# A change to a kernel

A Trainium2 kernel in Tile. Each change is traced through the code before it is run; then its result is given, and at the end why.

## The inputs

From the reference program:

~~~python
kernel_name = 'mk_gnn_ffn_d4_gnn_r16_c24d12'
~~~

The reference program's inputs, by name, type and shape:

~~~text
x: float32 [3125, 256]
src: int32 [53125]
dst: int32 [53125]
edge_attr_64: float32 [53125, 64]
edge_weight: float32 [53125]
L0_gnn_W: float32 [256, 256]
L0_gnn_b: float32 [256]
L0_gnn_a_src: float32 [1, 8, 32]
L0_gnn_a_trg: float32 [1, 8, 32]
L0_ffn_Wr: float32 [256, 8]
L0_ffn_br: float32 [8]
L0_ffn_W1: float32 [8, 256, 512]
L0_ffn_b1: float32 [8, 512]
L0_ffn_W2: float32 [8, 512, 256]
L0_ffn_b2: float32 [8, 256]
L0_ffn_gamma: float32 [256]
L0_ffn_beta: float32 [256]
L1_gnn_weight: float32 [256, 256]
L1_ffn_router_w1: float32 [256, 128]
L1_ffn_router_b1: float32 [128]
L1_ffn_router_w2: float32 [128, 6]
L1_ffn_router_b2: float32 [6]
L1_ffn_expert_w1: float32 [6, 256, 256]
L1_ffn_expert_b1: float32 [6, 256]
L1_ffn_expert_w2: float32 [6, 256, 256]
L1_ffn_expert_b2: float32 [6, 256]
L1_ffn_expert_w3: float32 [6, 256, 256]
L1_ffn_expert_b3: float32 [6, 256]
L2_gnn_W1: float32 [256, 256]
L2_gnn_b1: float32 [256]
L2_gnn_W2: float32 [256, 256]
L2_gnn_b2: float32 [256]
L2_gnn_W3: float32 [256, 256]
L2_gnn_b3: float32 [256]
L2_ffn_router_w: float32 [32, 256]
L2_ffn_router_b: float32 [32]
L2_ffn_W1: float32 [32, 256, 64]
L2_ffn_b1: float32 [32, 64]
L2_ffn_W2: float32 [32, 64, 256]
L2_ffn_b2: float32 [32, 256]
L3_gnn_W1: float32 [320, 256]
L3_gnn_b1: float32 [256]
L3_gnn_W2: float32 [256, 256]
L3_gnn_b2: float32 [256]
L3_gnn_Wg: float32 [320, 256]
L3_gnn_bg: float32 [256]
L3_gnn_gamma: float32 [256]
L3_gnn_beta: float32 [256]
L3_ffn_gamma: float32 [256]
L3_ffn_beta: float32 [256]
L3_ffn_Wr: float32 [256, 8]
L3_ffn_br: float32 [8]
L3_ffn_W1: float32 [8, 256, 512]
L3_ffn_b1: float32 [8, 512]
L3_ffn_W2: float32 [8, 512, 256]
L3_ffn_b2: float32 [8, 256]
~~~

## The kernel

This version passes the check below. Parts that the changes do not touch are left out, as marked.

~~~python
import itertools
from contextlib import ExitStack, contextmanager
import concourse.bass as bass
import concourse.tile as tile
from concourse import bass_isa, mybir
from concourse._compat import with_exitstack
from concourse.masks import make_identity
F32 = mybir.dt.float32
I32 = mybir.dt.int32
BF16 = mybir.dt.bfloat16
F32R = mybir.dt.float32r
AF = mybir.ActivationFunctionType
ALU = mybir.AluOpType
AX = mybir.AxisListType
P = 128
N = 3125
NB = 25
LAST = N - (NB - 1) * P
NPAD = P * NB
D = 256
KD = D // P
# ... lines 22 to 28 left out
NW = T3 // CW
# ... lines 30 to 34 left out
EPS = 1e-5
GROUPS = [(g, min(4, NB - g)) for g in range(0, NB, 4)]
SLACK = 511
PANEL = P * NB * P
def nodes(b):
    return LAST if b == NB - 1 else P
# ... lines 41 to 43 left out
def gnn_ffn_kernel(ctx: ExitStack, tc: tile.TileContext, a: dict, out: bass.AP):
    nc = tc.nc
    V, S, PE, G = nc.vector, nc.scalar, nc.tensor, nc.gpsimd
    dram = ctx.enter_context(tc.tile_pool(name="dram", bufs=1, space=bass.MemoryType.DRAM))
    keep = ctx.enter_context(tc.tile_pool(name="keep", bufs=1))
# ... lines 49 to 57 left out
    def banks(n, sums=0):
        with ExitStack() as es:
            pools = [es.enter_context(tc.tile_pool(name=f"psum{len(psum)}{i}", bufs=k, space=bass.MemoryType.PSUM))
                     for i, k in enumerate((n, sums)) if k]
            psum.append(pools)
            yield Reuse(pools)
            psum.pop()
    def bank(name):
        return psum[-1][0].tile([P, 512], F32, tag="bank", name=name)
    def sum_bank(name):
        return psum[-1][1].tile([P, 512], F32, tag="sums", name=name)
# ... lines 69 to 77 left out
        nc.sync.dma_start(t, bass.AP(tensor=vec.tensor, offset=vec.offset, ap=[[0, P], [1, n]]))
# ... lines 79 to 86 left out
    xl = keep.tile([P, NB, D], F32, name="xl")
    xT = keep.tile([P, KD, NPAD], F32, name="xT")
# ... lines 89 to 94 left out
    before = keep.tile([P, P], F32, name="before")
    V.memset(before, 1.0)
    G.affine_select(out=before, in_=before, pattern=[[-1, P]], compare_op=ALU.is_gt, fill=0.0, base=0,
                    channel_multiplier=1)
# ... lines 99 to 101 left out
    G.iota(pcol, pattern=[[0, 1]], base=0, channel_multiplier=1, allow_small_or_imprecise_dtypes=True)
    iota_m = keep.tile([P, 32], F32, name="iota_m")
    G.iota(iota_m, pattern=[[1, 32]], base=-64, channel_multiplier=0, allow_small_or_imprecise_dtypes=True)
    src_i = keep.tile([P, T], I32, name="src_i")
    nc.sync.dma_start(src_i, a["src_c"])
    dcol = keep.tile([P, T], F32, name="dcol")
    sidx = keep.tile([P, T], I32, name="sidx")
    dinv = keep.tile([P, NB], F32, name="dinv")
    rows_d = dram.tile([2, EPAD], F32, name="rows_d")
    adj = dram.tile([NB * PANEL + P, 2], F32, name="adj")
    acc0 = [dram.tile([NPAD + P, MW], F32, name=f"acc0_{k}") for k in range(NACC)]
    acc3 = [dram.tile([NPAD + P, D], F32, name=f"acc3_{k}") for k in range(NACC)]
# ... lines 114 to 118 left out
    def same_target(pool, rows, j, t):
        m = pool.tile([P, P], F32, name="same")
        V.tensor_scalar(m, rows[:, j * P : (j + 1) * P], dcol[:, t : t + 1], None, op0=ALU.is_equal)
        return m
    def stats(pool, src, g, n, eps=EPS):
        mv = pool.tile([P, 4, 2], F32, name="mv")
        for i in range(n):
            st = pool.tile([P, 6], F32, name="bnst")
            V.bn_stats(st, src[:, g + i, :])
            V.bn_aggr(mv[:, i, :], st)
        V.tensor_scalar_add(mv[:, :n, 1], mv[:, :n, 1], eps)
        S.activation(mv[:, :n, 1], mv[:, :n, 1], AF.Sqrt)
        V.reciprocal(mv[:, :n, 1], mv[:, :n, 1])
        return mv
    def normed(dst, src, mv, i):
        V.tensor_scalar(dst, src, mv[:, i, 0:1], mv[:, i, 1:2], op0=ALU.subtract, op1=ALU.mult)
    def turn(src, dstT, g, n):
        for k in range(KD):
            p = bank("turn")
# ... lines 138 to 150 stand in the diff
    def softmax(pool, v, nb, e, name):
        m = pool.tile([P, nb], F32, name=f"{name}_m")
        V.tensor_reduce(m, v, axis=AX.X, op=ALU.max)
        o = pool.tile([P, nb, e], F32, name=f"{name}_o")
        V.tensor_tensor(o, v, m[:, :, None].to_broadcast([P, nb, e]), op=ALU.subtract)
        S.activation(o, o, AF.Exp)
        s = pool.tile([P, nb], F32, name=f"{name}_s")
        V.tensor_reduce(s, o, axis=AX.X, op=ALU.add)
# ... lines 159 to 161 left out
    def first_max(pool, v, nb, e, name):
        m = pool.tile([P, nb], F32, name=f"{name}_m")
        V.tensor_reduce(m, v, axis=AX.X, op=ALU.max)
        oh = pool.tile([P, nb, e], F32, name=f"{name}_oh")
        at = iota_m[:, None, :e].to_broadcast([P, nb, e])
        V.tensor_tensor(oh, v, m[:, :, None].to_broadcast([P, nb, e]), op=ALU.is_equal)
        V.tensor_tensor(oh, oh, at, op=ALU.mult)
        i = pool.tile([P, nb], F32, name=f"{name}_i")
        V.tensor_reduce(i, oh, axis=AX.X, op=ALU.min)
        V.tensor_tensor(oh, at, i[:, :, None].to_broadcast([P, nb, e]), op=ALU.is_equal)
        return m, oh
    def top2(pool, v, nb, e, name):
# ... lines 174 to 180 left out
        V.tensor_tensor(w2, m2, m1, op=ALU.subtract)
        S.activation(w2, w2, AF.Exp)
# ... lines 183 to 185 left out
        V.tensor_tensor(w2, w2, w1, op=ALU.mult)
# ... lines 187 to 224 left out
    def gather(dst, table, idx):
        return G.indirect_dma_start(out=dst, out_offset=None, in_=table,
                             in_offset=bass.IndirectOffsetOnAxis(ap=idx, axis=0)).ins
    def scatter_add(table, idx, src):
        return G.indirect_dma_start(out=table, out_offset=bass.IndirectOffsetOnAxis(ap=idx, axis=0), in_=src,
                             in_offset=None, compute_op=ALU.add).ins
# ... lines 231 to 239 left out
        for v, by, to in ((src, float(P - NB * P * P), e), (dst, float(PANEL - P), q)):
# ... lines 241 to 244 left out
        V.tensor_tensor(q, q, dst, op=ALU.add)
        V.tensor_tensor(e, e, q, op=ALU.add)
    def edges_and_gat():
        with ExitStack() as es:
# ... lines 249 to 255 left out
            with tc.tile_pool(name="zeros", bufs=1) as zp:
# ... lines 257 to 283 left out
                with tc.tile_pool(name="proj", bufs=3) as pp:
                    hst = pool.tile([P, 2, NB, HEADS], F32, name="hst")
                    t0_v = t0.rearrange("(b p) d -> p b d", p=P)
                    for b in range(NB):
# ... lines 288 to 292 left out
                        for w, vec in ((0, as_all), (1, at_all)):
                            pr = pp.tile([P, D], F32, name="pr")
                            V.tensor_tensor(pr, hp, vec, op=ALU.mult)
                            V.tensor_reduce(hst[:, w, b, :], pr.rearrange("p (h f) -> p h f", h=HEADS),
                                            axis=AX.X, op=ALU.add)
                for w, t in ((0, hs_d), (1, ht_d)):
                    nc.sync.dma_start(t.rearrange("(b p) h -> p b h", p=P), hst[:, w])
            with tc.tile_pool(name="prep", bufs=2) as pp, tc.tile_pool(name="prep1", bufs=1) as p1:
# ... lines 301 to 339 left out
            with tc.tile_pool(name="attn", bufs=1) as ap:
# ... lines 341 to 359 left out
            with tc.tile_pool(name="msg", bufs=4) as mp, tc.tile_pool(name="msgr", bufs=2) as rp:
# ... lines 361 to 377 left out
        with tc.tile_pool(name="l0end", bufs=3) as pool:
# ... lines 379 to 393 left out
    def ffn0(step=None):
# ... lines 395 to 397 left out
        with tc.tile_pool(name="f0", bufs=1) as pool, tc.tile_pool(name="f0w", bufs=2) as wp:
# ... lines 399 to 437 left out
            for i, (oh, wt) in enumerate(chosen):
# ... lines 439 to 442 left out
                at = pool.tile([P, 1], I32, name=f"at{i}")
# ... lines 444 to 450 left out
            for g, n in GROUPS:
                c = n * P
                hT = wp.tile([P, 2, FB, 512], F32, name="hT")
                for i in range(2):
                    for f in range(FB):
                        hidden(hT[:, i, f, :c], AF.Gelu, [w1[:, i, k, f * P : (f + 1) * P] for k in range(KD)],
                               [xT[:, k, g * P : g * P + c] for k in range(KD)], c, b1c[:, i, f : f + 1])
# ... lines 458 to 460 left out
                for j in range(n):
# ... lines 462 to 466 left out
                    V.tensor_tensor(z[:, j, :], z[:, j, :], xl[:, g + j, :], op=ALU.add)
                    if step:
                        step()
                mv = stats(wp, z, 0, n)
                for j in range(n):
                    normed(z[:, j, :], z[:, j, :], mv, j)
                    V.tensor_tensor(z[:, j, :], z[:, j, :], gamma, op=ALU.mult)
                    V.tensor_tensor(z[:, j, :], z[:, j, :], beta, op=ALU.add)
                    r = nodes(g + j)
                    V.tensor_tensor(x[:r, g + j, :], x[:r, g + j, :], z[:r, j, :], op=ALU.add)
    def gnn1(table=adj, plane=1, step=None):
        norm_x()
        with tc.tile_pool(name="g1", bufs=1) as pool, tc.tile_pool(name="g1p", bufs=3) as pp:
            w = load_k(pool, a["L1_gnn_weight"], D, "w")
            xw = pool.tile([P, NB, D], F32, name="xw")
            for b in range(NB):
                p = bank("xw")
                times(p[:, :D], xT, b, w, slice(0, D))
                move(xw[:, b, :], p[:, :D])
# ... lines 486 to 494 stand in the diff
    def zero_slots(zero):
        w = zero.shape[1] // D * D
        flat = xs.rearrange("(p b) d -> p (b d)", p=P)
# ... lines 498 to 501 left out
    class Stream:
        def __init__(self, steps, blocks=STREAM):
            self.steps, self.left, self.active = steps, list(blocks), []
        def complete(self, b):
            if self.left and b == sum(self.left[0]) - 1:
                self.active.append(self.steps(*self.left.pop(0)))
        def step(self, most=9):
            self.active = [it for i, it in enumerate(self.active) if i >= most or next(it, self) is not self]
        def rest(self, most=9):
            for b in range(NB):
                self.complete(b)
            while self.active:
                self.step(most)
    class Routed:
        def __init__(self, pool, E, k, size, packed, own):
            self.E, self.k, self.size, self.packed, self.own = E, k, size, packed, own
            self.groups = (N * k + E * (size - 1)) // size
            n_routed[0] += 1
            self.name = f"slots{n_routed[0]}"
# ... lines 521 to 524 left out
            self.run_ = pool.tile([P, E], F32, name="run")
            self.base = pool.tile([P, E], F32, name="base")
            V.tensor_scalar(self.base, iota_w[:, :E], float(CAP if own else 0), None, op0=ALU.mult)
            V.tensor_copy(self.run_, self.base)
            self.marks = [pool.tile([P, NB, E], F32, name=f"marks{i}") for i in range(k)]
            self.slot = [pool.tile([P, NB], F32, name=f"slot{i}") for i in range(k)]
            self.sent = [pool.tile([P, NB], I32, name=f"sent{i}") for i in range(k)]
            self.back = [pool.tile([P, NB], I32, name=f"back{i}") for i in range(k)] if own else self.sent
            self.n, self.end, self.excl = (pool.tile([P, E], F32, name=f"groups{i}") for i in range(3))
# ... lines 534 to 539 stand in the diff
                    out=xs, out_offset=bass.IndirectOffsetOnAxis(ap=at[: nodes(b), b : b + 1], axis=0),
                    in_=xl[: nodes(b), b, :], in_offset=None).ins
                tc.declare_no_dep(ins, group=self.name, reason="no two tokens have one slot")
                tc.add_to_no_dep_group(self.name, ins)
        def place(self, pool, g, n):
# ... lines 545 to 553 left out
            for i, w in enumerate((self.all_ones, self.upto)):
                PE.matmul(part(i), w[: nodes(g)], both[: nodes(g)], start=True, stop=True)
# ... lines 556 to 561 left out
            V.tensor_tensor(place, place, part(1), op=ALU.subtract)
            for m, f, at in zip(self.marks, self.slot, self.sent):
                t = pool.tile([P, 4, E], F32, name="here")
                V.tensor_tensor(t[:, :n], place, m[:, g : g + n, :], op=ALU.mult)
                V.tensor_reduce(f[:, g : g + n], t[:, :n], axis=AX.X, op=ALU.add)
                if self.own:
                    V.tensor_copy(at[:, g : g + n], f[:, g : g + n])
            if self.own:
                for b in range(g, g + n):
                    self.send(b)
        def in_groups(self):
            for m, f, at in zip(self.marks, self.slot, self.back):
# ... lines 574 to 576 left out
                V.tensor_copy(at, f)
        def count(self, pool):
# ... lines 579 to 583 left out
            V.tensor_tensor(count, self.run_, self.base, op=ALU.subtract)
# ... lines 585 to 587 left out
            V.tensor_tensor(more, count[:, :, None].to_broadcast([P, E, J]),
                            iota_w[:, None, :J].to_broadcast([P, E, J]), op=ALU.is_gt)
            V.tensor_reduce(self.n, more, axis=AX.X, op=ALU.add)
            V.tensor_tensor_scan(self.end, self.all_ones[:, :E], self.n, 0.0, op0=ALU.mult, op1=ALU.add)
            V.tensor_tensor(self.excl, self.end, self.n, op=ALU.subtract)
            V.scalar_tensor_tensor(self.base, self.excl, float(size), self.base, op0=ALU.mult, op1=ALU.subtract)
            if not self.own:
                self.in_groups()
            V.tensor_tensor(past, iota_w[:, :NG, None].to_broadcast([P, NG, E]),
                            self.end[:, None, :].to_broadcast([P, NG, E]), op=ALU.is_ge)
            V.tensor_reduce(self.owner, past, axis=AX.X, op=ALU.add)
            V.tensor_scalar(self.owner, self.owner, float(E - 1), None, op0=ALU.min)
            V.tensor_scalar(f, self.owner, float(P), pcol, op0=ALU.mult, op1=ALU.add)
            V.tensor_copy(self.rows, f)
            if self.own:
                V.tensor_tensor(past, past, self.n[:, None, :].to_broadcast([P, NG, E]), op=ALU.mult)
                V.tensor_reduce(self.near, past, axis=AX.X, op=ALU.add)
                V.tensor_tensor(self.near, iota_w[:, :NG], self.near, op=ALU.subtract)
                V.tensor_scalar(self.near, self.near, float(CAP // size - 1), float(size // 2), op0=ALU.min,
                                op1=ALU.mult)
                V.scalar_tensor_tensor(f, self.owner, float(CAP // 2), self.near, op0=ALU.mult, op1=ALU.add)
# ... lines 609 to 614 stand in the diff
                y = pool.tile([P, D], F32, name=f"back{i}", bufs=6)
                gather(y[: nodes(b)], ys[: self.groups * self.size, :], at[: nodes(b), b : b + 1])
                out.append(y)
            return out
        def run(self, pool, ahead, stages, compute):
            n = 2 * P // self.size
            rows = "(p j) d -> p j d" if n == 1 else "(j p) d -> p j d"
# ... lines 622 to 624 left out
            def slots(t, s):
                return t[s * 2 * P : (s + 1) * 2 * P, :].rearrange(rows, p=P)
            def bring(s):
                ws[s] = []
                for q in range(s * n, s * n + n):
                    w = pool.tile([P, self.packed.shape[1]], F32, name="packed", bufs=n * (ahead + stages + 1))
                    gather(w, self.packed, self.rows[:, q : q + 1])
                    ws[s].append(w)
            def come(s):
                xg = pool.tile([P, 2, D], F32, name="xg", bufs=ahead + 1)
                if self.own:
                    gather(xg.rearrange("p j d -> p (j d)"), xs.rearrange("(r j) d -> r (j d)", j=2),
                           self.first[:, s : s + 1])
# ... lines 638 to 647 stand in the diff
                    self.send(b)
            for s in range(steps + ahead + stages):
                if s < steps:
# ... lines 651 to 654 left out
                if 0 <= r < steps:
                    xg = loaded.pop(r)
                    p = bank("turn")
# ... lines 658 to 662 left out
                    move(xg_t.rearrange("p k c -> p (k c)"), p)
                    turned[r] = xg_t
                r = s - ahead
# ... lines 666 to 671 stand in the diff
            normed(xl[:, g + i, :], x[:, g + i, :], mv, i)
    def turn_steps(g, n):
        for k in range(KD):
            p = bank("turn")
            for i in range(n):
# ... lines 677 to 688 stand in the diff
            self.weights = [pool.tile([P, NB], F32, name=f"share{i}") for i in range(2)]
        def take(self, pool, lg, g, n, E):
            for i, (m, w) in enumerate(top2(pool, lg, n, E, f"top{n}")):
                V.tensor_copy(self.routed.marks[i][:, g : g + n, :], m)
                V.tensor_copy(self.weights[i][:, g : g + n], w)
    class Experts1:
        E = 6
        def __init__(self, es):
            self.pool = pool = es.enter_context(tc.tile_pool(name="f1", bufs=1))
# ... lines 698 to 701 left out
            self.routed = Routed(pool, self.E, 2, 2 * P, a["L1_ffn_packed"], True)
            self.top = TopTwo(pool, self.routed)
# ... lines 704 to 706 left out
        def steps(self, g, n):
# ... lines 708 to 713 left out
            for k in range(KD):
                PE.matmul(p[:, :c], self.rw1[:, k, :], xT[:, k, g * P : g * P + c], start=(k == 0), stop=(k == KD - 1))
# ... lines 716 to 722 left out
            yield
            lg = wp.tile([P, n, E], F32, name=f"lg{n}")
            V.tensor_tensor(lg, p[:, : n * E].rearrange("p (b e) -> p b e", e=E),
# ... lines 726 to 732 stand in the diff
                    w = w[0]
                    at = 3 * KD * D
                    for i in range(2):
                        h = wp.tile([P, KD, 2 * P], F32, name=f"h{i}")
                        for m in range(KD):
                            hidden(h[:, m, :], AF.Relu,
                                   [w[:, (i * KD + k) * D + m * P : (i * KD + k) * D + (m + 1) * P]
                                    for k in range(KD)], [src[:, k, :] for k in range(KD)], 2 * P, w[:, at : at + 1])
                            at += 1
                        src = h
                        yield
                    p = bank("y")
                    for j in range(2):
                        for k in range(KD):
                            PE.matmul(p[:, j * D : (j + 1) * D], src[:, k, j * P : (j + 1) * P],
                                      w[:, (2 * KD + k) * D : (2 * KD + k + 1) * D], start=(k == 0),
                                      stop=(k == KD - 1))
# ... lines 750 to 756 stand in the diff
            ws = [load_k(pool, a[f"L2_gnn_W{i}_T"], D, f"w{i}") for i in (1, 2, 3)]
            bs = [load(pool, a[f"L2_gnn_b{i}_c"], [P, KD], f"b{i}") for i in (1, 2)]
            b3 = row_to_all(pool, a["L2_gnn_b3"], D, "b3")
            dinv_r = pool.tile([P, NPAD], F32, name="dinv_r")
            for g, n in GROUPS:
# ... lines 762 to 766 left out
            hT = xT
            for layer in range(3):
                for b in range(NB):
# ... lines 770 to 773 left out
                    else:
                        S.mul(src[:, b, :], p[:, :D], dinv[:, b : b + 1])
                if layer < 2:
                    def done(k, g, n, p):
                        cols = slice(g * P, (g + n) * P)
                        z = zp.tile([P, 512], F32, name="z")
                        V.tensor_tensor(z[:, : n * P], p, dinv_r[:, cols], op=ALU.mult)
                        S.activation(xT[:, k, cols], z[:, : n * P], AF.Relu, bias=bs[layer][:, k : k + 1])
                    with tc.tile_pool(name="g2pT", bufs=3) as pp:
                        by_target_T(pp, src, table, 0, done)
                else:
                    def done(b, p):
                        z = zp.tile([P, D], F32, name="z3")
                        V.scalar_tensor_tensor(z, p, dinv[:, b : b + 1], b3, op0=ALU.mult, op1=ALU.add)
                        V.tensor_tensor(x[: nodes(b), b, :], z[: nodes(b)], x[: nodes(b), b, :], op=ALU.add)
                    with tc.tile_pool(name="g2p", bufs=2) as pp:
                        by_target(pp, src, table, 0, done)
    class Experts2:
# ... lines 792 to 816 left out
        def run(self):
            H = self.H
            with tc.tile_pool(name="f2w", bufs=2) as wp:
                hs = []
                for i in range(3):
                    h = self.pool.tile([P, 2, P], F32, name=f"hs{i}")
                    V.memset(h[H : 2 * H], 1.0)
                    hs.append(h)
                self.routed.count(wp)
                turns = itertools.count()
                def compute(src, ws, yg):
                    h = hs[next(turns) % 3]
                    p = bank("hidden")
                    for j, w in enumerate(ws):
                        for k in range(KD):
                            PE.matmul(p[:H, j * P : (j + 1) * P], w[:, k * H : (k + 1) * H],
                                      src[:, k, j * P : (j + 1) * P], start=(k == 0), stop=(k == KD - 1))
                        S.activation(h[:H, j, :], p[:H, j * P : (j + 1) * P], AF.Relu,
                                     bias=w[:H, KD * H + D : KD * H + D + 1])
                    yield
                    p = bank("y")
                    for j, w in enumerate(ws):
                        PE.matmul(p[:, j * D : (j + 1) * D], h[: H + 1, j, :], w[: H + 1, KD * H : KD * H + D],
                                  start=True, stop=True)
                    V.tensor_scalar_max(yg.rearrange("p j d -> p (j d)"), p, 0.0)
                self.routed.run(wp, 5, 2, compute)
                for b in range(NB):
                    y, = self.routed.fetch(wp, b)
                    r = nodes(b)
                    V.tensor_tensor(x[:r, b, :], x[:r, b, :], y[:r], op=ALU.add)
    def gnn3():
        DE = 64
        norm_x()
        table = dram.tile([NPAD, 2 * D], F32, name="t3")
        with tc.tile_pool(name="g3", bufs=1) as pool, tc.tile_pool(name="g3w", bufs=4) as wp, \
                tc.tile_pool(name="g3r", bufs=2) as rp:
# ... lines 853 to 855 left out
            for i, (wn, bn) in enumerate((("L3_gnn_W1", "L3_gnn_b1"), ("L3_gnn_Wg", "L3_gnn_bg"))):
                cols = slice(i * D, (i + 1) * D)
# ... lines 858 to 865 left out
            rows = table.rearrange("(b p) c -> p b c", p=P)
# ... lines 867 to 872 left out
            for c in range(-(-T3 // CT)):
                drow = index_rows(rp, 0, c, "drow3")
                for j0 in range(0, min(CT, T3 - c * CT), 4):
                    t0 = c * CT + j0
                    at = wp.tile([DE, 4 * P], F32, name="at")
# ... lines 878 to 909 left out
            with tc.tile_pool(name="g3e", bufs=2) as ep:
                for g, n in GROUPS:
                    total = sum_tables(ep, acc3, D, g, n)
                    V.tensor_tensor(total[:, :n], total[:, :n], xl[:, g : g + n, :], op=ALU.add)
                    mv = stats(ep, total, 0, n)
# ... lines 915 to 921 left out
    class Experts3:
        E, F = 8, 512
        def __init__(self, es):
            self.pool = pool = es.enter_context(tc.tile_pool(name="f3", bufs=1))
# ... lines 926 to 929 left out
            self.routed = Routed(pool, self.E, 2, 2 * P, a["L3_ffn_packed"], True)
            self.top = TopTwo(pool, self.routed)
# ... lines 932 to 934 left out
        def steps(self, g, n):
# ... lines 936 to 938 left out
            mv = stats(wp, xl, g, n)
            for i in range(n):
                z = xl[:, g + i, :]
                normed(z, z, mv, i)
            yield
            z = xl[:, g : g + n, :]
# ... lines 945 to 950 left out
            for j in range(n):
                times(p[:, j * E : (j + 1) * E], xT, g + j, self.wr, slice(0, E))
            yield
            lg = wp.tile([P, n, E], F32, name=f"lg{n}")
            V.tensor_tensor(lg, p[:, : n * E].rearrange("p (b e) -> p b e", e=E),
# ... lines 956 to 962 stand in the diff
                def compute(src, w, yg):
                    w = w[0]
                    w2, b1 = KD * F, KD * F + FB * D
                    h = wp.tile([P, FB, 2 * P], F32, name="h")
                    for f in range(FB):
                        hidden(h[:, f, :], AF.Gelu, [w[:, k * F + f * P : k * F + (f + 1) * P] for k in range(KD)],
                               [src[:, k, :] for k in range(KD)], 2 * P, w[:, b1 + f : b1 + f + 1])
                    yield
                    p = bank("y")
                    for j in range(2):
                        for f in range(FB):
                            PE.matmul(p[:, j * D : (j + 1) * D], h[:, f, j * P : (j + 1) * P],
                                      w[:, w2 + f * D : w2 + (f + 1) * D], start=(f == 0), stop=(f == FB - 1))
# ... lines 976 to 982 stand in the diff
        with banks(8):
            norm_x()
        table = dram.tile([NPAD, 2 * D], F32, name="t3w")
        with ExitStack() as es:
# ... lines 987 to 989 left out
            ep = work.enter_context(tc.tile_pool(name="v3e", bufs=1))
# ... lines 991 to 993 left out
            for i, (wn, bn) in enumerate((("L3_gnn_W1", "L3_gnn_b1"), ("L3_gnn_Wg", "L3_gnn_bg"))):
                cols = slice(i * D, (i + 1) * D)
                nc.sync.dma_start(wx[:, :, cols], a[wn][:D, :].rearrange("(k p) c -> p k c", p=P))
                nc.sync.dma_start(we[:, cols], a[wn][D:, :])
                v = a[bn]
                nc.sync.dma_start(b_all[:, cols], bass.AP(tensor=v.tensor, offset=v.offset, ap=[[0, P], [1, D]]))
# ... lines 1000 to 1003 left out
            rows = table.rearrange("(b p) c -> p b c", p=P)
            with banks(8):
                for b in range(NB):
                    p = bank("node")
                    times(p, xT, b, wx, slice(0, 2 * D))
                    nd = wp.tile([P, 2, D], F32, name="gate", bufs=4).rearrange("p j d -> p (j d)")
                    V.tensor_tensor(nd, p, b_all, op=ALU.add)
                    nc.sync.dma_start(rows[:, b, :], nd)
            two = lambda ap: ap.rearrange("p (j c) -> p j c", j=2)
            def enter(g):
                at = wp.tile([DE, GT * P], F32, name="at", bufs=4)
                nc.sync.dma_start(at, a["edge_attr_T"][:, g * GT * P : (g + 1) * GT * P])
# ... lines 1016 to 1067 left out
            def finish(g, n):
# ... lines 1069 to 1072 left out
                mv = stats(ep, total, 0, n)
# ... lines 1074 to 1088 left out
            with banks(2) as beside_banks, banks(4, 2):
                entered, ready = {}, {}
                for g in range(T3 // GT + 2):
# ... lines 1092 to 1097 left out
                    if g >= 2:
                        add_up(g - 2, ready.pop(g - 2))
# ... lines 1100 to 1102 left out
    def gnn1_pairs(stream, w, steps):
        norm_x()
        SB = 5
        with tc.tile_pool(name="v1", bufs=1) as pool, tc.tile_pool(name="v1p", bufs=9) as pp, \
                tc.tile_pool(name="v1n", bufs=3) as np_:
            xw = pool.tile([P, NB, D], F32, name="xw")
            scaled = None
            for b in range(NB):
                p = bank("xw")
                times(p[:, :D], xT, b, w, slice(0, D))
                scaled = move(xw[:, b, :], p[:, :D]) or scaled
            view = adj2[: NB * PANEL, :].rearrange("(b p s d) c -> b p s (d c)", b=NB, p=P, s=NB)
            for b in range(NB):
# ... lines 1116 to 1118 left out
                for c in range(0, NB, SB):
                    piece = pp.tile([P, SB, P, 2], F32, name="piece")
                    ins = nc.sync.dma_start(piece.rearrange("p s d c -> p s (d c)"), view[b, :, c : c + SB, :]).ins
                    tc.add_to_no_dep_group("reads", ins)
                    behind(S.copy(number[:, c : c + SB, :], piece[:, :, :, 0]).ins, scaled, "the pieces come late")
# ... lines 1124 to 1127 left out
                        stream.step()
                r = nodes(b)
                V.tensor_tensor(x[:r, b, :], p[:r, :D], x[:r, b, :], op=ALU.add)
                stream.complete(b)
# ... lines 1132 to 1138 stand in the diff
            b3 = row_to_all(pool, a["L2_gnn_b3"], D, "b3")
            src = pool.tile([P, NB, 2, D], F32R, name="src2")
            def products(layer):
                for b in range(NB):
                    p = bank("hw")
                    times(p[:, :D], xT, b, ws[layer], slice(0, D))
                    S.mul(src[:, b, 0, :], p[:, :D], dinv[:, b : b + 1])
                    V.scalar_tensor_tensor(src[:, b, 1, :], p[:, :D], dinv[:, b : b + 1], src[:, b, 0, :].bitcast(F32),
                                           op0=ALU.mult, op1=ALU.subtract)
            SB = 5
            view = adj_n.rearrange("(b p s d) c -> b p s (d c)", b=NB, p=P, s=NB)
            with tc.tile_pool(name="v2pT", bufs=3) as pp:
                dinv_r = xl.rearrange("p b d -> p (b d)")[:, :NPAD]
                for g, n in GROUPS:
# ... lines 1153 to 1157 left out
                for layer in range(2):
                    products(layer)
                    for g, n in GROUPS:
# ... lines 1161 to 1174 left out
                        cols = slice(g * P, (g + n) * P)
# ... lines 1176 to 1180 left out
            with tc.tile_pool(name="v2p", bufs=2) as pp:
# ... lines 1182 to 1205 left out
    SPANS = (12, 9, 7, 4)
# ... lines 1207 to 1234 left out
        nc.sync.dma_start(bass.AP(tensor=adj2.tensor, offset=adj2.offset,
                                  ap=[[2 * (NB * P + 1), P], [2 * (PANEL + P), NB], [1, 1]]), one)
    def behind(ins, other, reason):
        tc.add_manual_dep(ins, other.name,
                          mybir.DependencyInfo(mybir.DependencyClass.NoSync, mybir.DependencyReason.DATA),
                          reason=reason)
    last_gather, last_flush, n_put = [None], [None], [0]
    EARLY = 32
    def put(t):
        n = LAST3 if t == T3 - 1 else P
        ins = G.indirect_dma_start(out=adj2, out_offset=bass.IndirectOffsetOnAxis(ap=pair_i[:n, t : t + 1], axis=0),
                                   in_=both_w[:n, t, :], in_offset=None).ins
        tc.declare_no_dep(ins, group="pairs", reason="no two edges have one entry")
        tc.add_to_no_dep_group("pairs", ins)
        tc.declare_no_dep(ins, group="reads", reason="what was read has no target of this edge")
        n_put[0] += 1
        behind(ins, (last_gather if t < EARLY else last_flush)[0], "behind the attention")
    def pairs(keep1, pool):
        Q, L, HL = T3 // 4, 4 * P, 2 * P
        def row(name, vec, first, n):
# ... lines 1255 to 1263 left out
        V.scalar_tensor_tensor(key, di, float(NPAD), si, op0=ALU.mult, op1=ALU.add)
# ... lines 1265 to 1284 left out
        first = keep1.tile([Q, L], F32, name="pair_f")
        V.tensor_scalar(first, number, 1024.0, None, op0=ALU.is_lt)
        loop = keep1.tile([Q, L], F32, name="pair_l")
        V.tensor_tensor(loop, di[:, mid], si[:, mid], op=ALU.is_equal)
        V.scalar_tensor_tensor(number, number, 1.0, loop, op0=ALU.add, op1=ALU.add)
# ... lines 1290 to 1293 left out
        own = loop
        G.iota(own, pattern=[[1, L]], base=NB * PANEL, channel_multiplier=L, allow_small_or_imprecise_dtypes=True)
        V.tensor_tensor(df, df, own, op=ALU.subtract)
        V.tensor_tensor(df, df, first, op=ALU.mult)
        V.tensor_tensor(df, df, own, op=ALU.add)
        yield
        for v, to in ((df, pair_i), (number, both_w[:, :, 0]), (w, both_w[:, :, 1])):
# ... lines 1301 to 1309 left out
    def gat_windows(zero, one):
# ... lines 1311 to 1313 left out
        with ExitStack() as es:
# ... lines 1315 to 1318 left out
            top = pool.tile([P, NW + 1], F32, name="top")
# ... lines 1320 to 1327 left out
            small = es.enter_context(tc.tile_pool(name="v0s", bufs=3))
            with banks(8):
                norm_x()
                with tc.tile_pool(name="v0p", bufs=1) as wp, tc.tile_pool(name="v0h", bufs=4) as pp:
# ... lines 1332 to 1348 left out
                    rows = table.rearrange("(b p) c -> p b c", p=P)
# ... lines 1350 to 1377 left out
            fixed = es.enter_context(tc.tile_pool(name="v0f", bufs=1, space=bass.MemoryType.PSUM))
# ... lines 1379 to 1382 left out
            weights = fixed.tile([P, 2, P], F32, name="weights")
# ... lines 1384 to 1435 left out
            run = [top[:, NW:]]
            def close(g, c0, n):
# ... lines 1438 to 1441 left out
                scale = small.tile([P, 12], F32, name="scale")
# ... lines 1443 to 1457 left out
                def fold(b, n):
                    part = big.tile([P, 4, MW], F32, name="part0", bufs=2)
                    nc.sync.dma_start(part[:, :n], acc0[g][b * P : (b + n) * P, :].rearrange("(b p) w -> p b w", p=P))
                    at = slice(b, b + n)
# ... lines 1462 to 1478 left out
            first = [sum(SPANS[:i]) for i in range(len(SPANS))]
            zeros = itertools.chain(zero_sums(zero), zero_pairs(zero))
            with tc.tile_pool(name="v0n", bufs=1) as near, banks(3, 2), \
                    tc.tile_pool(name="v0v", bufs=1, space=bass.MemoryType.PSUM) as vals:
# ... lines 1483 to 1512 left out
    iota_w = keep.tile([P, P], F32, name="iota_w")
    G.iota(iota_w, pattern=[[1, P]], base=0, channel_multiplier=0, allow_small_or_imprecise_dtypes=True)
# ... lines 1515 to 1520 left out
    with tc.tile_pool(name="win", bufs=1) as pool, banks(4):
# ... lines 1522 to 1540 left out
        V.tensor_scalar(wrow, low, pcol, None, op0=ALU.add)
# ... lines 1542 to 1549 left out
        V.tensor_scalar(early, early, 12582912.0, 12582912.0, op0=ALU.add, op1=ALU.subtract)
        V.tensor_scalar(early, early, float(P), None, op0=ALU.mult)
        V.tensor_tensor(early, low[:1], early, op=ALU.is_lt)
        off = pool.tile([1, 1], F32, name="off")
        V.tensor_reduce(off, early, axis=AX.X, op=ALU.max)
        later = pool.tile([P, T3], I32, name="later")
        nc.sync.dma_start(later, a["dst_s"])
        again = pool.tile([P, T3], F32, name="again")
        V.tensor_tensor(again, di, later, op=ALU.is_equal)
        met = pool.tile([P, 1], F32, name="met")
        V.tensor_reduce(met, again, axis=AX.X, op=ALU.add)
# ... lines 1561 to 1566 left out
        V.tensor_tensor(both[:, 0:1], both[:, 0:1], both[:, 1:2], op=ALU.subtract)
        V.tensor_tensor(both[:, 0:1], both[:, 0:1], off, op=ALU.subtract)
        V.tensor_scalar(flag, both[:, 0:1], 0.0, None, op0=ALU.max)
    fits = nc.values_load(flag[0:1, 0:1], min_val=0, max_val=NW)
    with tc.If(fits == NW) as cmp, ExitStack() as first_experts:
        both_w = first_experts.enter_context(tc.tile_pool(name="both", bufs=1)).tile([P, T3, 2], F32, name="both_w")
        f1 = Experts1(first_experts)
        w_sums = load_k(f1.pool, a["L1_gnn_weight"], D, "w_sums")
        with tc.tile_pool(name="adj1", bufs=1) as keep1:
            zero = keep1.tile([P, NB * P // 2], F32, name="zero0")
            V.memset(zero, 0.0)
            one = keep1.tile([P, NB], F32, name="one0")
            V.memset(one, 1.0)
            gat_windows(zero, one)
            slots = zero_slots(zero)
            steps = (put(t) for t in range(T3))
            some(steps, (last_chunk(0) + 1) * CW)
            with banks(8):
                ffn0(lambda: some(slots, 1))
        f1.work(first_experts)
# ... lines 1587 to 1593 stand in the diff
            f2.work(es)
            gnn2_split(f2.stream)
            f2.stream.rest()
            f2.run()
        with ExitStack() as es:
# ... lines 1599 to 1608 stand in the diff
                gnn()
                with ExitStack() as es:
                    f = experts(es)
# ... lines 1612 to 1620 stand in the diff
    def columns(v):
        v = v.reshape(*v.shape[:-1], -1, P)
        return np.moveaxis(v, -1, 0)
    src, dst, loops = a.pop("src"), a.pop("dst"), np.arange(N, dtype=np.int32)
# ... lines 1625 to 1641 left out
    weight = a.pop("edge_weight")
    a["weight_n"] = np.pad(weight, (NEAR, T3 * P - NE + NEAR))
    a["weight_c"] = np.concatenate([weight, np.zeros(EPAD - NE, weight.dtype)]).reshape(T, P).T
    attr = a.pop("edge_attr_64")
    a["edge_attr_T"] = np.concatenate([attr, np.zeros((T3 * P - NE, attr.shape[1]), attr.dtype)]).T
    for name in ("L0_ffn_b1", "L2_gnn_b1", "L2_gnn_b2"):
        a[name + "_c"] = columns(a.pop(name))
    def packed(*parts):
        cols = [v.reshape(v.shape[0], -1, P, v.shape[-1]).swapaxes(1, 2).reshape(v.shape[0] * P, -1) for v in parts]
        return np.concatenate(cols, axis=1)
    def every(v):
        return np.repeat(v[:, None, :], P, axis=1)
    def rows(v):
# ... lines 1655 to 1678 left out
~~~

## The check

Each version is built for the chip and then run in the instruction-level simulator with its race detector on. The run must end, and the outputs must be finite and agree with the reference within bounds. A version can fail by a data race, a semaphore race, a deadlock, NaN or inf, wrong values, a read of memory that it has not written, or a refusal by the build. The simulator fills memory that was never written with NaN and refuses most reads of bytes that still belong to an earlier tile. Tile gives a tile its slot at its first write; tiles of one tag take their slots in the order in which the code first writes them, while other ready work may be reordered; a deadlock over slots is found when the kernel is built. The race detector takes semaphore waits and drains, with what follows from them, as order. Queue order serves between TensorE's matmuls and transposes, except in the row-tile case below; on another engine it does not order a compute instruction's write after an earlier compute instruction's read, whatever the distance. It also counts as data races, when nothing orders them, two engines on one PSUM bank and 32-partition quadrant, reads included; two matmuls from different row tiles of one tiling mode into one bank and quadrant; and two Pool instructions in which different Q7 cores both read or both write the same 16 partitions, the cores being counted from each operand's start partition. A wait on an engine's compute instruction covers its earlier compute instructions. Most reads of SBUF or PSUM bytes last written under another tensor's name are refused, padding included.

## Change 1, to the kernel above

~~~diff
--- before.py
+++ after.py
@@ -138,13 +138,15 @@
             for i in range(n):
                 PE.transpose(p[:, i * P : (i + 1) * P], src[:, g + i, k * P : (k + 1) * P], ident)
             move(dstT[:, k, g * P : (g + n) * P], p[:, : n * P])
+    def norm_group(pool, g, n):
+        mv = stats(pool, x, g, n)
+        for i in range(n):
+            normed(xl[:, g + i, :], x[:, g + i, :], mv, i)
+        turn(xl, xT, g, n)
     def norm_x():
         with tc.tile_pool(name="norm", bufs=3) as pool:
             for g, n in GROUPS:
-                mv = stats(pool, x, g, n)
-                for i in range(n):
-                    normed(xl[:, g + i, :], x[:, g + i, :], mv, i)
-                turn(xl, xT, g, n)
+                norm_group(pool, g, n)
     def times(p, lhsT, b, w, cols):
         for k in range(KD):
             PE.matmul(p, lhsT[:, k, b * P : (b + 1) * P], w[:, k, cols], start=(k == 0), stop=(k == KD - 1))
@@ -486,9 +488,14 @@
             by_target(pp, xw, table, plane,
                       lambda b, p: V.tensor_tensor(x[: nodes(b), b, :], p[: nodes(b)], x[: nodes(b), b, :],
                                                    op=ALU.add), step)
+    def put_out(g, n):
+        r = nodes(g)
+        nc.sync.dma_start(out[g * P : g * P + n * r, :].rearrange("(b p) d -> p b d", p=r), x[:r, g : g + n, :])
     CAP = -(-N // (2 * P)) * 2 * P
     xs = dram.tile([8 * CAP, D], F32, name="xs")
     ys = dram.tile([8192, D], F32, name="ys")
+    COLS = 64
+    yt = dram.tile([2 * NPAD + COLS * P, D], F32, name="yt")
     n_routed = [0]
     STREAM = ((0, 4), (4, 4), (8, 4), (12, 4), (16, 3), (19, 3), (22, 2), (24, 1))
     STREAM3 = ((0, 4), (4, 4), (8, 4), (12, 4), (16, 4), (20, 2), (22, 1), (23, 1), (24, 1))
@@ -534,6 +541,13 @@
             self.owner, self.near, self.f = (pool.tile([P, self.groups], F32, name=f"of{i}") for i in range(3))
             self.rows = pool.tile([P, self.groups], I32, name="rows")
             self.first = pool.tile([P, self.groups], I32, name="first")
+            if own:
+                self.token = pool.tile([P, 2, NB], F32, name="token")
+                G.iota(self.token, pattern=[[NPAD, 2], [P, NB]], base=0, channel_multiplier=1,
+                       allow_small_or_imprecise_dtypes=True)
+                self.spare_rows = pool.tile([P, COLS], F32, name="spare_rows")
+                G.iota(self.spare_rows, pattern=[[P, COLS]], base=2 * NPAD, channel_multiplier=1,
+                       allow_small_or_imprecise_dtypes=True)
         def send(self, b):
             for at in self.sent:
                 ins = G.indirect_dma_start(
@@ -609,6 +623,38 @@
                 V.tensor_scalar(f, f, pcol, None, op0=ALU.add)
                 V.tensor_copy(self.first, f)
                 self.in_groups()
+        def tokens(self, pool):
+            self.row = pool.tile([P, COLS], I32, name="row", bufs=1)
+            row_f = pool.tile([P, 2, COLS], F32, name="row_f", bufs=1)
+            p = sum_bank("rows")
+            halves, cols = [], []
+            for i, f in enumerate(self.slot):
+                u, r, h = (pool.tile([P, NB], F32, name=f"{v}_of{i}", bufs=1) for v in "urh")
+                V.tensor_scalar(r, f, 1.0 / (2 * P), -0.499, op0=ALU.mult, op1=ALU.add)
+                V.tensor_scalar(r, r, 12582912.0, 12582912.0, op0=ALU.add, op1=ALU.subtract)
+                V.scalar_tensor_tensor(u, r, -2.0 * P, f, op0=ALU.mult, op1=ALU.add)
+                V.tensor_scalar(h, u, 0.5, -0.25, op0=ALU.mult, op1=ALU.add)
+                V.tensor_scalar(h, h, 12582912.0, 12582912.0, op0=ALU.add, op1=ALU.subtract)
+                V.scalar_tensor_tensor(u, h, -2.0, u, op0=ALU.mult, op1=ALU.add)
+                V.scalar_tensor_tensor(u, r, 2.0, u, op0=ALU.mult, op1=ALU.add)
+                halves.append(h)
+                cols.append(u)
+            yield
+            for b in range(NB):
+                n = nodes(b)
+                for i in range(2):
+                    at = pool.tile([P, P], F32, name="at_p", bufs=2)
+                    V.tensor_scalar(at, iota_w, halves[i][:, b : b + 1], None, op0=ALU.is_equal)
+                    to = pool.tile([P, 2, COLS], F32, name="at_q", bufs=2)
+                    V.tensor_scalar(to[:, 0], iota_w[:, :COLS], cols[i][:, b : b + 1], None, op0=ALU.is_equal)
+                    S.activation(to[:, 1], to[:, 0], AF.Copy, scale=self.token[:, i, b : b + 1])
+                    PE.matmul(p[:, : 2 * COLS], at[:n], to[:n].rearrange("p w c -> p (w c)"),
+                              start=(b == 0 and i == 0), stop=(b == NB - 1 and i == 1))
+                if b % 4 == 3:
+                    yield
+            V.tensor_scalar(row_f[:, 0], p[:, :COLS], -1.0, 1.0, op0=ALU.mult, op1=ALU.add)
+            V.tensor_tensor(row_f[:, 0], row_f[:, 0], self.spare_rows, op=ALU.mult)
+            V.tensor_tensor(self.row, row_f[:, 0], p[:, COLS : 2 * COLS], op=ALU.add)
         def fetch(self, pool, b):
             out = []
             for i, at in enumerate(self.back):
@@ -638,10 +684,24 @@
                 else:
                     nc.sync.dma_start(xg, slots(xs, s))
                 loaded[s] = xg
+            rows_of = self.tokens(pool) if self.own else iter(())
+            made = []
             def group(r):
-                yg = pool.tile([P, 2, D], F32, name="yg", bufs=3)
+                yg = pool.tile([P, 2, D], F32, name="yg", bufs=7 if self.own else 3)
                 yield from compute(turned.pop(r), ws.pop(r), yg)
-                nc.sync.dma_start(slots(ys, r), yg)
+                if self.own:
+                    made.append((r, yg))
+                else:
+                    nc.sync.dma_start(slots(ys, r), yg)
+            def to_tokens():
+                while made:
+                    r, yg = made.pop(0)
+                    for j in range(2):
+                        at = self.row[:, 2 * r + j : 2 * r + j + 1]
+                        ins = G.indirect_dma_start(out=yt, out_offset=bass.IndirectOffsetOnAxis(ap=at, axis=0),
+                                                   in_=yg[:, j], in_offset=None).ins
+                        tc.declare_no_dep(ins, group=self.name + "t", reason="no two slots have one row")
+                        tc.add_to_no_dep_group(self.name + "t", ins)
             if not self.own:
                 bring(0)
                 for b in range(NB):
@@ -666,6 +726,8 @@
                 if 0 <= r < steps:
                     active.append(group(r))
                 active = [it for it in reversed([it for it in reversed(active) if next(it, self) is not self])]
+                if next(rows_of, self) is self:
+                    to_tokens()
     def norm_blocks(pool, g, n):
         mv = stats(pool, x, g, n)
         for i in range(n):
@@ -677,12 +739,17 @@
                 PE.transpose(p[:, i * P : (i + 1) * P], xl[:, g + i, k * P : (k + 1) * P], ident)
             yield
             move(xT[:, k, g * P : (g + n) * P], p[:, : n * P])
-    def add_back(pool, routed, weights):
-        for b in range(NB):
-            for y, w in zip(routed.fetch(pool, b), weights):
-                r = nodes(b)
-                xb = x[:r, b, :]
-                V.scalar_tensor_tensor(xb, y[:r], w[:r, b : b + 1], xb, op0=ALU.mult, op1=ALU.add)
+    def add_back(pool, weights, then):
+        for g, n in GROUPS:
+            for i, w in enumerate(weights):
+                y = pool.tile([P, 4, D], F32, name=f"back{i}", bufs=1)
+                first = i * NPAD + g * P
+                nc.sync.dma_start(y[:, :n], yt[first : first + n * P, :].rearrange("(b p) d -> p b d", p=P))
+                for b in range(g, g + n):
+                    r = nodes(b)
+                    xb = x[:r, b, :]
+                    V.scalar_tensor_tensor(xb, y[:r, b - g], w[:r, b : b + 1], xb, op0=ALU.mult, op1=ALU.add)
+            then(g, n)
     class TopTwo:
         def __init__(self, pool, routed):
             self.routed = routed
@@ -726,7 +793,7 @@
                             self.rb2[:, None, :].to_broadcast([P, n, E]), op=ALU.add)
             self.top.take(wp, softmax(wp, lg, n, E, f"sm{n}"), g, n, E)
             yield from self.routed.place(wp, g, n)
-        def run(self):
+        def run(self, then=lambda g, n: None):
             with tc.tile_pool(name="f1w", bufs=3) as wp:
                 self.routed.count(wp)
                 def compute(src, w, yg):
@@ -750,7 +817,7 @@
                     V.tensor_tensor(yg, p.rearrange("p (j d) -> p j d", j=2),
                                     w[:, None, at : at + D].to_broadcast([P, 2, D]), op=ALU.add)
                 self.routed.run(wp, 3, 3, compute)
-                add_back(wp, self.routed, self.top.weights)
+                add_back(wp, self.top.weights, then)
     def gnn2(table=adj):
         norm_x()
         with tc.tile_pool(name="g2", bufs=1) as pool, tc.tile_pool(name="g2z", bufs=3) as zp:
@@ -956,7 +1023,7 @@
                             self.br[:, None, :].to_broadcast([P, n, E]), op=ALU.add)
             self.top.take(wp, lg, g, n, E)
             yield from self.routed.place(wp, g, n)
-        def run(self):
+        def run(self, then=lambda g, n: None):
             F, FB = self.F, self.F // P
             with tc.tile_pool(name="f3w", bufs=3) as wp:
                 self.routed.count(wp)
@@ -976,7 +1043,7 @@
                     V.tensor_tensor(yg, p.rearrange("p (j d) -> p j d", j=2),
                                     w[:, None, b1 + FB : b1 + FB + D].to_broadcast([P, 2, D]), op=ALU.add)
                 self.routed.run(wp, 3, 2, compute)
-                add_back(wp, self.routed, self.top.weights)
+                add_back(wp, self.top.weights, then)
     def gnn3_windows(experts):
         DE = 64
         GT = 4
@@ -1132,7 +1199,6 @@
                 nc.scalar.dma_start(adj_n[b * PANEL : (b + 1) * PANEL, :].rearrange("(p f) c -> p (f c)", p=P),
                                     number.rearrange("p s d -> p (s d)"))
     def gnn2_split(stream):
-        norm_x()
         with tc.tile_pool(name="v2", bufs=1) as pool, tc.tile_pool(name="v2z", bufs=3) as zp:
             ws = [load_k(pool, a[f"L2_gnn_W{i}_T"], D, f"w{i}") for i in (1, 2, 3)]
             bs = [load(pool, a[f"L2_gnn_b{i}_c"], [P, KD], f"b{i}") for i in (1, 2)]
@@ -1587,7 +1653,8 @@
         with banks(8):
             gnn1_pairs(f1.stream, w_sums, steps)
             f1.stream.rest()
-            f1.run()
+        with banks(7, 1), tc.tile_pool(name="norm2", bufs=3) as norm_pool:
+            f1.run(lambda g, n: norm_group(norm_pool, g, n))
         first_experts.close()
         with banks(8), ExitStack() as es:
             f2 = Experts2(es)
@@ -1599,10 +1666,10 @@
             f3 = Experts3(es)
             f3.work(es)
             gnn3_windows(f3)
-            with banks(8):
-                f3.run()
+            with banks(7, 1):
+                f3.run(put_out)
     with cmp.Else():
-        with banks(8):
+        with banks(7, 1):
             edges_and_gat()
             ffn0()
             for gnn, experts in ((gnn1, Experts1), (gnn2, Experts2), (gnn3, Experts3)):
@@ -1612,9 +1679,8 @@
                     f.work(es)
                     f.stream.rest()
                     f.run()
-    for g, n in GROUPS:
-        r = nodes(g)
-        nc.sync.dma_start(out[g * P : g * P + n * r, :].rearrange("(b p) d -> p b d", p=r), x[:r, g : g + n, :])
+            for g, n in GROUPS:
+                put_out(g, n)
 def laid_out(inputs):
     import numpy as np
     a = {k: np.asarray(v) for k, v in inputs.items()}
~~~

### Trace

1. Hunks in order.
- `norm_group` is split out of `norm_x`; it writes `xl` and `xT`.
- `put_out`, `COLS = 64` and the DRAM tile `yt` (`2*NPAD + 64*P` = 14592 rows) are new.
- `Routed` gains `token` [P,2,NB] and `spare_rows` [P,64], filled by `G.iota`.
- `tokens`: the `sums` PSUM bank, tiles `row`, `row_f`, `u/r/h_of`, `at_p`, `at_q`, 50 matmuls.
- `group`: `yg` gets bufs 7 when `own`; `made` and `to_tokens` scatter into `yt`.
- The `run` loop advances `rows_of` once per trip.
- `add_back` reads `yt` by plain DMA into `back{i}` [P,4,D], bufs 1, then calls `then`.
- Both `run` methods take `then`.
- `gnn2_split` loses `norm_x()`.
- `banks(7, 1)` and pool `norm2` surround the runs; the Else branch gets `banks(7, 1)`; the output DMA moves.

2. Does slot f map to the row and column that the scatter uses? With size 256, n = 1 and the layout is "(p j) d", so f = 256r + 2p + j.
- f = 255: 0.99609 − 0.499 = 0.497 rounds to r = 0. f = 256: 0.501 rounds to 1. f = 0: −0.499 rounds to 0.
- u = 255: 127.5 − 0.25 = 127.25 gives h = 127. u = 254: 126.75 gives 127.
- The column is 2r + (u − 2h) = 2r + j, the same as `self.row[:, 2 * r + j ...]`.
- `groups`: (6250 + 6·255)//256 = 30 and (6250 + 8·255)//256 = 32. The highest column is 63, inside `COLS`.
- Lines 574 to 576 of `in_groups` are left out. They sit before `V.tensor_copy(at, f)`, and `count` calls `in_groups` before `run`, so `self.slot` holds what `back` held when it indexed `ys`.

3. The sum in PSUM. `start=(b == 0 and i == 0)` opens the one group in the `sums` bank over columns 0..127 and all 128 partitions. The Trainium skill, PSUM — Partial Sum Buffer, states that such a first matmul clears the bits of its own bank only; other groups use tag `bank`, so none disturbs this one. For b = 24, `LAST` = 53 and `at[:n]`, `to[:n]` drop the padding tokens. Each slot receives at most one hit, so the token value, at most 3200 + 3124, arrives as a single product with 1.0. An empty slot gets `2*NPAD + 128c + p`, at most 6400 + 8064 + 127 = 14591, the last row. All indices are distinct, which bears out `declare_no_dep`. The last instruction reads one PSUM tensor and one SBUF tensor, which is legal.

4. Are seven `yg` slots enough? `tokens` yields once at the start and at b = 3, 7, 11, 15, 19, 23: seven yields on trips s = 0..6. It ends at s = 7, where `self.row` is written and `to_tokens` first runs.
- Group r starts at s = r + 3. Experts1 has two yields, so `yg` is written at s = r + 5: groups 0, 1, 2 wait at s = 7.
- Experts3 has one yield, so `yg` is written at s = r + 4: groups 0..3 wait, four of seven slots.
- Later trips flush each time, and the last trip (s = 35 and 36) lies past the last group's end. No tile waits on a release that is written after it.
- `at_p` and `at_q` are each consumed by the matmul that follows. `back0` of group g is released by its vector reads before g+4 needs the slot.

5. Who writes the rows that `add_back` reads? For g = 24, n = 1, i = 0: `first` = 3072, and the DMA reads `yt[3072:3200]`. Tokens cover rows 3072..3124 only, and spares start at 6400, so rows 3125..3199 are never written; for i = 1 the same holds for rows 6325..6399. No printed line zeroes `yt`. The simulator fills such memory with NaN, so partitions 53..127 of `y[:, 0]` receive NaN. The only reader is `y[:r, b - g]` with r = 53, so the NaN reaches no arithmetic. The check lists a read of unwritten memory as a failure; `yt` is one tensor of its own, partly written by indirect scatters under that name, so the refusal of another tile's bytes does not apply. The Trainium skill does not say how a DMA copy of such bytes is treated. This stays a possible fault, met at the end of `f1.run`.

6. Ordering on `yt`. The scatters skip dependencies only inside `self.name + "t"`. The reads in `add_back` belong to no group, so they wait on the scatters. Experts1's reads are in no group, so Experts3's scatters are ordered after them; Experts3 has a different `slots{n}` name, so its scatters are ordered after Experts1's scatters too.

7. `norm_group` inside `add_back` writes `xl[:, g+i]` after `x[:r, b]` is updated for both i, in code order. The earlier `send` reads of `xl` are outside any group with these vector writes. All seven groups are normed, replacing the removed `norm_x()`. Between the two stand `Experts2(es)` and `f2.work`, whose lines are left out. `turn` calls `bank` under `banks(7, 1)`.

8. PSUM count. 7 + 1 = 8 banks. In the Else branch seven `bank` slots replace eight; how many tiles `by_target_T` holds at once is in lines left out. Seven likely suffice.

9. SBUF space, per partition. `yg` grows from 6 to 14 KiB (+8). `back0/1` shrink from 2×6×1 = 12 KiB to 2×4 = 8 KiB (−4). `at_p` and `at_q` add 2 KiB; `row`, `row_f`, the six small tiles, `token` and `spare_rows` add about 2 KiB. `norm2` is under 1 KiB. Net growth is about 8 KiB in `f1w` and `f3w`. `packed` in Experts3 holds 6 slots of about 9.3 KiB each. The total cannot be formed from the printed lines.

10. `put_out`. For (24, 1): r = 53, rows 3072..3124. For the others r = 128. In the If branch each call follows the last write of `x[:, g:g+n]`; in the Else branch the loop follows the final `f.run()`. Both branches write all 3125 rows.

11. The two new iotas write different tiles from start partition 0, so each Q7 core keeps to its own 16 partitions. `S.activation` with `AF.Copy` and a pointer scale reads and writes SBUF fp32, and touches disjoint halves of `to`.

12. Weighing. No fault is certain. First in time would be a refusal for space (step 9), which the small growth does not suggest. The riskiest new access is the DMA of the 75 unwritten rows of `yt` per plane at g = 24 (step 5); `y[:r, b - g]` keeps their content out of every result. The index arithmetic, slot counts and bank use close. The forecast is a pass, with the unwritten-row read as the main alternative.

Verdict before the run: it passes the check (chance of passing: 62 in 100).

### Result

The version produced NaN or inf.

~~~text
NonfiniteError: yt_102 has 19200 nan elements, 58.59375%
~~~

## Trying a fix

Step 5 of the trace found this fault. For group (24, 1), `add_back` reads 128 rows of `yt`, of which 75 are unwritten. They give 75 · 256 = 19200 `nan` elements, and 75/128 is the 58.59375% of the message. The read has to stop at `nodes(g)` rows.

~~~diff
--- before.py
+++ after.py
@@ -744,6 +744,7 @@
             for i, w in enumerate(weights):
                 y = pool.tile([P, 4, D], F32, name=f"back{i}", bufs=1)
-                first = i * NPAD + g * P
-                nc.sync.dma_start(y[:, :n], yt[first : first + n * P, :].rearrange("(b p) d -> p b d", p=P))
+                first, full = i * NPAD + g * P, nodes(g)
+                nc.sync.dma_start(y[:full, :n],
+                                  yt[first : first + n * full, :].rearrange("(b p) d -> p b d", p=full))
                 for b in range(g, g + n):
                     r = nodes(b)
~~~

Group (24, 1) now reads rows 3072..3124 and 6272..6324, all of them token rows that the scatters fill, and the vector reads stop at partition 53 too. The other groups have 128 full partitions per block, so their transfers are unchanged. No tile, slot or bank is added, and the build already passed. What remains is a fault that this stop hid in `norm_group` or in the later Experts3 run, which seems unlikely. Chance of passing: 87 in 100.

The patched version passed the check.

The run confirms that ending the load at `nodes(g)` rows lets the whole version pass, build and race detector included; the patched version was not run on a chip. The patch cures the fault: the unwritten rows are no longer read. It adds no order and gives up nothing of the change, and the printed code shows no other load of `yt`. No run tested the change's other hunks alone.

## Why change 1 failed

The deciding rule comes from the message: in this check a DMA source holding NaN stops the run, whether or not arithmetic uses the copy. The original `fetch` gathered only `y[: nodes(b)]`, and from `ys`, whose slots the groups had all written.

By the code, only the checker objects: the load stays inside `yt`, and `y[:r, b - g]` never consumes partitions 53..127. The failing version was not run on a chip.

The trace in hindsight. Step 5 found the access and the rows, noted "so the NaN reaches no arithmetic", and left the read open as "a possible fault". The false step is step 12, which says "No fault is certain" and forecasts a pass as if NaN counted only when a compute instruction reads it.

The printed code made the load certain on every schedule: its extent does not depend on data, and no scatter index falls in the missing rows. The failure list of the check names "NaN or inf" without limiting it to values that arithmetic uses, and step 5 itself says that partitions 53..127 of `y[:, 0]` "receive NaN". That pointed to a failure, whereas step 12 named the read only as the main alternative to a pass.

One figure in step 9 has no support in the printed lines: the offsets in `compute` reach 1024 + 1024 + 4 + 256 = 2308 floats, 9232 bytes or 9.0 KiB, where the step says about 9.3. The doubts about space in step 9 and about seven banks in step 8 did not come true: the patched version builds and passes with both unchanged.

To carry over. When a gather limited to `nodes(b)` rows is replaced by a plain DMA over whole blocks of a DRAM table filled by scatters, list the rows the scatters can reach and compare them with the load's extent for the last, partial block. A load of unwritten float32 rows of such a table fails this check as NaN even where later instructions slice those rows away.
